# A change to a kernel

A Trainium2 kernel in raw Bass. Each change is traced through the code before it is run; then its result is given, and at the end why.

## The inputs

From the reference program:

~~~python
kernel_name = 'mk_adj_preln_d2_adj_r2_c246d4'
~~~

The reference program's inputs, by name, type and shape:

~~~text
x: float32 [32, 256, 512]
adj: float32 [256, 256]
L0_gnn_W_lang: float32 [512, 512]
L0_gnn_W_grav: float32 [512, 512]
L0_gnn_W_V: float32 [512, 512]
L0_gnn_W_O: float32 [512, 512]
L0_gnn_gate_logit: float32 []
L0_gnn_log_sigma: float32 []
L1_gnn_bias: float32 [512]
~~~

## The kernel

This version passes the check below.

~~~python
from contextlib import ExitStack
import concourse.bass as bass
from concourse import mybir
F32 = mybir.dt.float32
F32R = mybir.dt.float32r
ALU = mybir.AluOpType
ACT = mybir.ActivationFunctionType
P = 128
LN_EPS = 1e-5
EPS = 1e-8
def adjacency_block(nc, x, adj, w_lang_t, w_grav_t, w_v, w_o_t, gate_logit, log_sigma, bias, out):
    B, N, D = x.shape
    DC = D // P
    NC = N // P
    GP = 2
    C = GP * NC
    PAIRS = B // GP
    assert (D, N) == (512, 256) and PAIRS % 2 == 0 and PAIRS >= 4 and DC == C == 4
    x_pairs = x.rearrange("(p g) (k r) d -> p r (g k) d", g=GP, r=P)
    out_pairs = out.rearrange("(p g) (k r) d -> p r (g k) d", g=GP, r=P)
    with ExitStack() as ctx:
        def sb(name, shape, dt=F32):
            return ctx.enter_context(nc.sbuf_tensor(name, shape, dt))
        def hi_lo(name, shape):
            return [sb(name + "_hi", shape, F32R), sb(name + "_lo", shape, F32R)]
        def sem(name):
            return ctx.enter_context(nc.semaphore(name))
        ring = [ctx.enter_context(nc.psum_tensor(f"ring{j}", [P, 512], F32)) for j in range(3)]
        rows = ctx.enter_context(nc.psum_tensor("rows", [P, GP, N], F32))
        gram = [[ctx.enter_context(nc.psum_tensor(f"gram{b}{k}", [P, 2, N], F32)) for k in range(NC)] for b in range(GP)]
        flat = lambda bank: bank[:].rearrange("p k n -> p (k n)")
        k_turned = [gram[b][0] for b in range(GP)]
        L, G = 0, 1
        PLACES = [(name, j) for name in ("yl_lo", "yg_lo", "x1_ready", "v_lo") for j in range(4)]
        TURNS_AND_OUTPUTS = [("hT_lo", 0), ("hT_lo", 1), ("out_ready", 0), ("hT_lo", 2), ("out_ready", 1), ("hT_lo", 3),
                             ("out_ready", 2), ("out_ready", 3)]
        H_TURNED = {0: (gram[0][0], 0), 1: (gram[0][1], 0), 3: (gram[1][0], 1)}
        PLACES += [place for place in TURNS_AND_OUTPUTS if place[0] != "hT_lo" or place[1] not in H_TURNED]
        assert len(PLACES) % 3 == 0
        def place_of(name, j):
            return PLACES.index((name, j))
        ident = sb("ident", [P, P])
        ones = sb("ones", [P, P])
        ones_r = sb("ones_r", [P, P], F32R)
        neg_half = sb("neg_half", [P, C])
        adj_raw = sb("adj_raw", [P, NC, N])
        mask = sb("mask", [P, NC, N])
        adj2 = hi_lo("adj2", [P, NC, N])
        bias_b = sb("bias_b", [P, D])
        scal = sb("scal", [P, 12])
        GATE, LSIG, E_GATE, SIGMA, DEN, W_L, W_G, TWO_S2, INV, NEG_INV = range(10)
        a_form = [hi_lo("a_lang", [P, DC, D]), hi_lo("a_grav", [P, DC, D])]
        w_vo = hi_lo("w_vo", [P, DC, D]) + [sb("w_vo_half", [P, DC, D], F32R)]
        x_in = [sb(f"x_in{i}", [P, C, D]) for i in range(2)]
        x1 = sb("x1", [P, C, D])
        h = sb("h", [P, C, D])
        hT = hi_lo("hT", [P, DC, C * P])
        y = hi_lo("y", [P, 2, DC, C * P])
        v = hi_lo("v", [P, C, D])
        kernels = sb("kernels", [P, 2 * GP, NC * N])
        kl = [kernels[:, b].rearrange("p (k n) -> p k n", k=NC) for b in range(GP)]
        kg = [kernels[:, GP + b].rearrange("p (k n) -> p k n", k=NC) for b in range(GP)]
        q_sb = sb("q_sb", [P, C, 2 * N])
        kT = [hi_lo(f"kT{b}", [P, NC, N]) for b in range(GP)]
        h1s = hi_lo("h1s", [P, C, D])
        sq_b = sb("sq_b", [P, GP, N])
        unused = adj_raw[:].rearrange("p k n -> p (k n)").bitcast(mybir.dt.bfloat16).rearrange("p (a c n) -> p a c n", a=2, c=C)
        inexact = kT[0][0][:].rearrange("p k n -> p (k n)")
        most_inexact, is_inexact = sb("most_inexact", [1, 1]), sb("is_inexact", [1, 1], mybir.dt.int32)
        def col(name, n=C, dt=F32):
            return sb("c_" + name, [P, n], dt)
        st0, st1 = sb("st0", [P, C, 6]), sb("st1", [P, C, 6])
        mv0, mv1 = sb("mv0", [P, C, 2]), sb("mv1", [P, C, 2])
        ve0, rs0, nm0 = col("ve0"), col("rs0"), col("nm0")
        ve1, rs1, nm1 = col("ve1"), col("rs1"), col("nm1")
        nrm2, nrm2c, rn, sq = col("nrm2"), col("nrm2c"), col("rn"), col("sq")
        sum_l, sum_g = col("sum_l"), col("sum_g")
        deg_l, degc_l, inv_l, fac_l = col("deg_l"), col("degc_l"), col("inv_l"), col("fac_l")
        degc_g, inv_g, fac_g = col("degc_g"), col("inv_g"), col("fac_g")
        raw = [kernels, x1]
        raw_v, raw_o = x_in[1], q_sb
        wn = [[y[a][:, kind] for a in range(2)] for kind in range(2)]
        wv_s, wo_s = v, h1s
        names = """wait_carrier ld_x_0 ld_x_1 ld_x_2 ld_x_3 x_moved ld_adj ld_small ld_l_0 ld_l_1 ld_l_2 ld_l_3
            ld_g_0 ld_g_1 ld_g_2 ld_g_3 ld_wv ld_wo st_out_0 st_out_1 st_out_2 st_out_3
            c_inexact mm_inexact c_ident c_ones c_mask c_adj2 c_exp c_col
            mm_wt_l mm_wt_g wn_l_hi wn_l_lo wn_g_hi wn_g_lo mm_a_l mm_a_g a_l_hi a_l_lo a_g_hi a_g_lo
            a_l_twice a_g_twice mm_low_l mm_low_g a_l_low a_g_low
            c_wv_hi c_wv_lo c_wo_hi c_wo_lo mm_wvo c_vo_hi c_vo_lo c_vo_half
            stat0 var0 rstd0 norm0 h_ready mm_t hT_hi hT_lo
            mm_yl yl_hi yl_lo mm_yg yg_hi yg_lo mm_v v_hi v_lo
            mm_q q_copied mm_s dg_l dg_g nrm_c rn_ready mm_bcl kl_mask kl_sum
            mm_bcg sqb y_lin y_dist kg_exp kg_sum
            col_l col_g kg_scaled k_ready mm_kt kT_hi kT_lo
            mm_o x1_ready stat1 var1 rstd1 norm1 h1_f h1_hi h1_lo x1_bias mm_l out_ready""".split()
        S = {n: sem(n) for n in names}
        KIND = "lg"
        def after(eng, name, per, p, n):
            value = per * p + n
            if isinstance(value, int) and value <= 0:
                return
            eng.wait_ge(S[name], value)
        def standing_alone(eng):
            eng.sem_inc(S["wait_carrier"], 1)
        f = lambda t: t.bitcast(F32)
        def pairs(eng, one_pair, last_pair):
            one_pair(0, 0, first=True)
            later_pairs(eng, one_pair, last_pair)
        def later_pairs(eng, one_pair, last_pair):
            with eng.Fori(0, (PAIRS - 2) // 2) as turn:
                one_pair(2 * turn + 1, 1)
                one_pair(2 * turn + 2, 0)
            last_pair()
        def ring_bank(name, j):
            if name == "hT_lo" and j in H_TURNED:
                return flat(H_TURNED[j][0])
            return ring[place_of(name, j) % 3][:]
        GRAMS = [flat(gram[b][k]) for b in range(GP) for k in range(NC)]
        turned_bank = [GRAMS, [ring[0][:], ring[1][:], ring[2][:], flat(rows)]]
        low_banks = [(ring[0][:], ring[1][:]), (ring[2][:], flat(rows))]
        def low_place(kind, j):
            if j == 3:
                return low_banks[kind][0][:, 0:3 * P]
            return low_banks[kind][1][:, (j - 1) * P:(2 * j - 1) * P]
        LAST = PAIRS - 1
        LAST_BANKS = {
            ("x1_ready", 0): (flat(gram[0][1]), ("y_lin", GP, LAST, 1)),
            ("x1_ready", 1): (flat(gram[1][1]), ("y_lin", GP, LAST, 2)),
            ("x1_ready", 2): (flat(gram[0][0]), ("kT_lo", GP, LAST, 1)),
            ("x1_ready", 3): (flat(gram[1][0]), ("kT_lo", GP, LAST, 2)),
            ("out_ready", 0): (flat(rows), ("kl_sum", C, LAST, C)),
            ("out_ready", 1): (ring_bank("out_ready", 1), ("out_ready", C, LAST, 2)),
            ("out_ready", 2): (flat(gram[0][1]), ("x1_ready", C, LAST, 1)),
            ("out_ready", 3): (flat(gram[1][1]), ("x1_ready", C, LAST, 2)),
        }
        def is_last(q):
            return isinstance(q, int) and q == LAST
        def result_bank(name, j, q):
            return LAST_BANKS[name, j][0] if is_last(q) else ring_bank(name, j)
        def x1_of(q):
            return x_in[LAST % 2] if is_last(q) else x1
        def affine_h1(eng, q, cs=range(C), half=0):
            after(eng, "norm1", 1, q, half + 1)
            standing_alone(eng)
            for c in cs:
                eng.tensor_scalar(h[:, c, :], x1_of(q)[:, c, :], rs1[:, c:c + 1], nm1[:, c:c + 1],
                                  ALU.mult, ALU.add).then_inc(S["h1_f"], 1)
        block = ctx.enter_context(nc.Block())
        @block.sync
        def _(sp):
            def load(p, par, c):
                sp.dma_start(x_in[par][:, c, :], x_pairs[p][:, c, :]).then_inc(S[f"ld_x_{c}"], 16)
            by_rows = lambda w: w.rearrange("(c r) e -> r c e", r=P)
            for j in range(DC):
                e = slice(j * P, (j + 1) * P)
                sp.dma_start(raw[L][:, :, e], by_rows(w_lang_t)[:, :, e]).then_inc(S[f"ld_l_{j}"], 16)
            for j in range(DC):
                e = slice(j * P, (j + 1) * P)
                sp.dma_start(raw[G][:, :, e], by_rows(w_grav_t)[:, :, e]).then_inc(S[f"ld_g_{j}"], 16)
            for c in range(C):
                load(0, 0, c)
            sp.dma_start(raw_v[:], by_rows(w_v)).then_inc(S["ld_wv"], 16)
            sp.dma_start(raw_o[:], by_rows(w_o_t)).then_inc(S["ld_wo"], 16)
            sp.dma_start(adj_raw[:], by_rows(adj)).then_inc(S["ld_adj"], 16)
            sp.wait_ge(S["c_wv_lo"], 1)
            for c in range(C):
                load(1, 1, c)
            def store(q, c):
                after(sp, "out_ready", C, q + 1, c + 1)
                sp.dma_start(out_pairs[q][:, c, :], x1_of(q)[:, c, :]).then_inc(S[f"st_out_{c}"], 16)
            def one_pair(p, par, first=False):
                if not first:
                    for c in range(C):
                        after(sp, "x_moved", C, p - 1, c + 1)
                        load(p + 1, 1 - par, c)
                    for c in range(C):
                        store(p - 1, c)
            def last_pair():
                for q in (LAST - 1, LAST):
                    for c in range(C):
                        store(q, c)
            pairs(sp, one_pair, last_pair)
            for c in range(C):
                sp.wait_ge(S[f"st_out_{c}"], 16 + 16 * PAIRS)
        @block.tensor
        def _(pe):
            def product(dst, lhs, rhs, terms, then=None, passes=((0, 0), (0, 1), (1, 0))):
                for t in range(terms):
                    for a, b in passes:
                        mm = pe.matmul(dst, lhs(a, t), rhs(b, t), start=(t == 0 and (a, b) == passes[0]),
                                       stop=(t == terms - 1 and (a, b) == passes[-1]))
                if then is not None:
                    mm.then_inc(S[then], 1)
            def bank(reader, j, p, prior=None):
                place = place_of(reader, j)
                name, j = PLACES[(place - 3) % len(PLACES)]
                ahead = {"hT_lo": 1, "x1_ready": -1}.get(name, 0)
                if prior is not None:
                    after(pe, *prior)
                else:
                    after(pe, name, 4, p + ahead - (place < 3), j + 1)
                return ring[place % 3][:]
            def turn_weights(kind):
                for j in range(DC):
                    pe.wait_ge(S[f"ld_{KIND[kind]}_{j}"], 16)
                    for c in range(DC):
                        mm = pe.transpose(turned_bank[kind][j][:, c * P:(c + 1) * P], raw[kind][:, c, j * P:(j + 1) * P], ident[:])
                    mm.then_inc(S["mm_wt_" + KIND[kind]], 1)
            def form_rows(kind):
                pe.wait_ge(S[f"wn_{KIND[kind]}_lo"], DC)
                for i in range(DC):
                    if kind == G:
                        pe.wait_ge(S["a_l_lo"], i + 1)
                    product(GRAMS[i][:, i * P:D], lambda a, t: wn[kind][a][:, t, i * P:(i + 1) * P],
                            lambda a, t: wn[kind][a][:, t, i * P:D], DC, "mm_a_" + KIND[kind])
            def form_low(kind):
                pe.wait_ge(S[f"a_{KIND[kind]}_hi"], DC)
                for j in range(1, DC):
                    for i in range(j):
                        mm = pe.transpose(low_place(kind, j)[:, i * P:(i + 1) * P],
                                          f(a_form[kind][0][:, i, j * P:(j + 1) * P]), ident[:])
                    mm.then_inc(S["mm_low_" + KIND[kind]], 1)
            def turn_h_chunk(p, j):
                if j == 0:
                    after(pe, "h_ready", C, p + 1, C)
                if j in H_TURNED:
                    dst, b = flat(H_TURNED[j][0]), H_TURNED[j][1]
                    after(pe, "kl_mask", GP, p, b + 1)
                    after(pe, "y_lin", GP, p, b + 1)
                else:
                    dst = bank("hT_lo", j, p)
                for c in range(C):
                    mm = pe.transpose(dst[:, c * P:(c + 1) * P], h[:, c, j * P:(j + 1) * P], ident[:])
                mm.then_inc(S["mm_t"], 1)
            def project_y(p, kind, js=range(DC)):
                for j in js:
                    name = f"y{KIND[kind]}_lo"
                    dst = bank(name, j, p)
                    if kind == L and j == 0:
                        after(pe, "v_lo", C, p - 1, C)
                    if kind == L and j == 2:
                        after(pe, "hT_lo", DC, p, 3)
                    a_hi, a_lo = a_form[kind]
                    for t in range(DC):
                        if kind == L and j == 0:
                            after(pe, "hT_hi", DC, p, t + 1)
                        pe.matmul(dst, a_hi[:, t, j * P:(j + 1) * P], hT[0][:, t, :], start=(t == 0), stop=False)
                    for t in range(j + 1):
                        mm = pe.matmul(dst, a_lo[:, t, j * P:(j + 1) * P], hT[0][:, t, :], start=False, stop=(t == j))
                    mm.then_inc(S[f"mm_y{KIND[kind]}"], 1)
            def project_v(p, js, first):
                for j in js:
                    dst = bank("v_lo", j, p, ("c_vo_lo", 0, 0, DC) if first and j < 3 else None)
                    product(dst, lambda a, t: hT[a][:, t, j * P:(j + 1) * P], lambda b, t: w_vo[b][:, t, :], DC, "mm_v",
                            ((0, 0), (0, 1), (1, 2)))
            def gram_products(p, b):
                after(pe, "yl_lo", DC, p, DC)
                after(pe, "yg_lo", DC, p, DC)
                after(pe, "hT_lo", DC, p, DC)
                after(pe, "kT_lo", GP, p - 1, b + 1)
                at = slice(b * N, (b + 1) * N)
                for k in range(NC):
                    c = NC * b + k
                    product(gram[b][k][:], lambda a, t: hT[a][:, t, c * P:(c + 1) * P], lambda a, t: y[a][:, :, t, at], DC, "mm_q")
            def mirror(p, b):
                after(pe, "q_copied", C, p, NC * (b + 1))
                for k in range(NC):
                    for kind in (G, L):
                        for j in range(NC):
                            at = kind * N + k * P
                            mm = pe.matmul(gram[b][k][:, kind, j * P:(j + 1) * P], q_sb[:, NC * b + j, at:at + P], ident[:],
                                           is_transpose=True, start=False, stop=True, skip_group_check=True)
                mm.then_inc(S["mm_s"], 1)
            def spread(column, done):
                for c in range(C):
                    b, k = divmod(c, NC)
                    mm = pe.transpose(rows[:, b, k * P:(k + 1) * P], column[:, c:c + 1].to_broadcast([P, P]), ident[:])
                mm.then_inc(S[done], 1)
            def spread_squares(p, first=False):
                if first:
                    pe.wait_ge(S["c_inexact"], 2)
                after(pe, "kl_sum", C, p - 1, C)
                after(pe, "dg_g", C, p, C)
                spread(sq, "mm_bcg")
            def spread_norms(p):
                after(pe, "sqb", 1, p, 1)
                after(pe, "rn_ready", 1, p, 1)
                spread(rn, "mm_bcl")
            def turn_k(q, bs=range(GP)):
                for b in bs:
                    after(pe, "k_ready", GP, q, b + 1)
                    if not is_last(q):
                        after(pe, "hT_lo", DC, q + 1, 4 if b else 1)
                    for m in range(NC):
                        for k in range(NC):
                            mm = pe.transpose(k_turned[b][:, m, k * P:(k + 1) * P], kl[b][:, k, m * P:(m + 1) * P], ident[:])
                    mm.then_inc(S["mm_kt"], 1)
            def free_bank(name, j, p):
                if is_last(p) and (name, j) == ("out_ready", 3):
                    return bank(name, j, p, ("v_lo", C, p, 3))
                if not is_last(p - 1):
                    return bank(name, j, p)
                dst, read = LAST_BANKS[name, j]
                after(pe, *read)
                return dst
            def attend(p, js=range(C)):
                for j in js:
                    b, k = divmod(j, NC)
                    dst = free_bank("x1_ready", j, p)
                    after(pe, "kT_lo", GP, p - 1, b + 1)
                    after(pe, "v_lo", C, p - 1, NC * (b + 1))
                    product(dst, lambda a, t: kT[b][a][:, t, k * P:(k + 1) * P], lambda a, t: v[a][:, NC * b + t, :], NC, "mm_o")
            def convolve(p, j, passes):
                b, m = divmod(j, NC)
                dst = free_bank("out_ready", j, p)
                after(pe, "h1_lo", C, p - 1, NC * (b + 1))
                product(dst, lambda a, t: adj2[a][:, t, m * P:(m + 1) * P], lambda a, t: h1s[a][:, NC * b + t, :], NC, "mm_l", passes)
            def one_pair(p, par, first=False, passes=None):
                project_y(p, L)
                if first:
                    pe.wait_ge(S["c_inexact"], 1)
                    pe.matmul(flat(rows), ones_r[:], inexact, start=True, stop=True).then_inc(S["mm_inexact"], 1)
                    pe.wait_ge(S["a_g_lo"], DC)
                    pe.wait_ge(S["a_g_twice"], DC - 1)
                    project_y(p, G)
                    pe.wait_ge(S["c_wv_lo"], 1)
                    pe.wait_ge(S["c_wo_lo"], 1)
                    for j in range(DC):
                        dst = bank("x1_ready", j, p, ("c_vo_lo", 0, 0, 1) if j == 3 else None)
                        product(dst, lambda a, t: wv_s[a][:, t, j * P:(j + 1) * P], lambda b, t: wo_s[b][:, t, :], DC, "mm_wvo")
                else:
                    project_y(p, G, (0, 1, 2))
                    turn_k(p - 1)
                    project_y(p, G, (3,))
                    attend(p)
                gram_products(p, 0)
                gram_products(p, 1)
                mirror(p, 0)
                if first:
                    pe.wait_ge(S["c_vo_half"], DC)
                project_v(p, (0,), first)
                mirror(p, 1)
                project_v(p, (1,), first)
                spread_squares(p, first)
                project_v(p, (2,), first)
                spread_norms(p)
                project_v(p, (3,), first)
                for name, j in TURNS_AND_OUTPUTS:
                    if name == "hT_lo":
                        turn_h_chunk(p, j)
                    elif not first:
                        convolve(p, j, passes)
            def last_pair(passes):
                project_y(LAST, L)
                project_y(LAST, G, (0, 1, 2))
                turn_k(LAST - 1)
                project_y(LAST, G, (3,))
                attend(LAST, (0,))
                gram_products(LAST, 0)
                attend(LAST, (1,))
                gram_products(LAST, 1)
                mirror(LAST, 0)
                attend(LAST, (2,))
                mirror(LAST, 1)
                attend(LAST, (3,))
                project_v(LAST, (0,), False)
                spread_squares(LAST)
                project_v(LAST, (1,), False)
                spread_norms(LAST)
                project_v(LAST, (2, 3), False)
                turn_k(LAST)
                convolve(LAST, 0, passes)
                attend(PAIRS, (0, 1))
                convolve(LAST, 1, passes)
                attend(PAIRS, (2, 3))
                convolve(LAST, 2, passes)
                convolve(LAST, 3, passes)
                for j in range(C):
                    convolve(PAIRS, j, passes)
            pe.wait_ge(S["c_ident"], 2)
            turn_weights(L)
            turn_weights(G)
            form_rows(L)
            form_rows(G)
            form_low(L)
            for j in range(DC):
                pe.wait_ge(S["h_ready"], C)
                pe.wait_ge(S["a_g_lo"], j + 1)
                for c in range(C):
                    mm = pe.transpose(GRAMS[j][:, c * P:(c + 1) * P], h[:, c, j * P:(j + 1) * P], ident[:])
                mm.then_inc(S["mm_t"], 1)
            form_low(G)
            pe.wait_ge(S["c_ones"], 3)
            pe.wait_ge(S["a_l_twice"], DC - 1)
            pe.wait_ge(S["a_l_low"], DC - 1)
            pe.wait_ge(S["a_g_low"], DC - 1)
            one_pair(0, 0, first=True)
            def later(passes):
                later_pairs(pe, lambda p, par: one_pair(p, par, passes=passes), lambda: last_pair(passes))
            pe.wait_ge(S["c_inexact"], 3)
            flag = pe.value_load(is_inexact[0:1, 0:1])
            with pe.If(flag == 0):
                later(((0, 0), (0, 1)))
            with pe.Else():
                later(((0, 0), (0, 1), (1, 0)))
        @block.scalar
        def _(act):
            def round_hi(dst, src, done):
                act.activation(dst, src, ACT.Copy).then_inc(S[done], 1)
            def split_hi(p, made, place, dst, done, js=range(4)):
                for j in js:
                    after(act, made, 4, p, j + 1)
                    round_hi(dst[:, j, :], ring_bank(place, j), done)
            def split_y(p, kind, js):
                n = KIND[kind]
                split_hi(p, f"mm_y{n}", f"y{n}_lo", y[0][:, kind], f"y{n}_hi", js)
            def halve(p, made, bank, js=range(DC)):
                for j in js:
                    after(act, made, DC, p, j + 1)
                    act.activation(hT[0][:, j, :], bank(j), ACT.Copy, scale=0.5).then_inc(S["hT_hi"], 1)
            def normalise_h(p, par):
                after(act, "norm0", 1, p, 1)
                after(act, "mm_t", DC, p - 1, DC)
                if not (isinstance(p, int) and p < 2):
                    after(act, "h1_lo", C, p - 2, C)
                for c in range(C):
                    act.activation(h[:, c, :], x_in[par][:, c, :], ACT.Relu, bias=nm0[:, c:c + 1],
                                   scale=rs0[:, c:c + 1]).then_inc(S["h_ready"], 1)
            def normalise_h1(q, cs=range(C), half=0):
                after(act, "norm1", 1, q, half + 1)
                if is_last(q):
                    after(act, "mm_l", C, q - 1, cs[-1] + 1)
                for c in cs:
                    h1 = dict(bias=nm1[:, c:c + 1], scale=rs1[:, c:c + 1])
                    act.activation(h1s[0][:, c, :], x1_of(q)[:, c, :], ACT.Relu, **h1).then_inc(S["h1_hi"], 1)
                    if is_last(q) and half == 0:
                        act.activation(h[:, c, :], x1_of(q)[:, c, :], ACT.Relu, **h1).then_inc(S["h1_f"], 1)
            def copy_q(p, cs):
                for c in cs:
                    after(act, "mm_q", C, p, c + 1)
                    act.activation(q_sb[:, c, :], GRAMS[c], ACT.Copy).then_inc(S["q_copied"], 1)
            def copy_sq_rows(p):
                after(act, "mm_bcg", 1, p, 1)
                act.activation(sq_b[:], rows[:], ACT.Copy).then_inc(S["sqb"], 1)
            def clamp_distance(q, b):
                after(act, "y_lin", GP, q, b + 1)
                for k in range(NC):
                    c = NC * b + k
                    act.activation(kg[b][:, k, :], kg[b][:, k, :], ACT.Relu, bias=sq[:, c:c + 1]).then_inc(S["y_dist"], 1)
            def gauss(q, b):
                after(act, "y_dist", C, q, NC * (b + 1))
                act.activation(kg[b][:], kg[b][:], ACT.Exp, scale=scal[:, NEG_INV:NEG_INV + 1]).then_inc(S["kg_exp"], 1)
            def scale_g(q, b):
                after(act, "col_g", 3 * GP, q, 3 * (b + 1))
                for k in range(NC):
                    c = NC * b + k
                    act.activation(kg[b][:, k, :], kg[b][:, k, :], ACT.Copy, scale=fac_g[:, c:c + 1]).then_inc(S["kg_scaled"], 1)
            def kernel_hi(q, bs=range(GP)):
                for b in bs:
                    after(act, "mm_kt", GP, q, b + 1)
                    round_hi(kT[b][0][:], k_turned[b][:], "kT_hi")
            def turned_weights_hi(kind):
                for j in range(DC):
                    act.wait_ge(S["mm_wt_" + KIND[kind]], j + 1)
                    round_hi(wn[kind][0][:, j, :], turned_bank[kind][j], f"wn_{KIND[kind]}_hi")
            def form_hi(kind, rows_of_a):
                for i in rows_of_a:
                    act.wait_ge(S["mm_a_" + KIND[kind]], i + 1)
                    round_hi(a_form[kind][0][:, i, i * P:D], GRAMS[i][:, i * P:D], f"a_{KIND[kind]}_hi")
            def form_low(kind):
                for j in range(1, DC):
                    act.wait_ge(S["mm_low_" + KIND[kind]], max(j, 2))
                    round_hi(a_form[kind][0][:, j, 0:j * P], low_place(kind, j), f"a_{KIND[kind]}_low")
            turned_weights_hi(L)
            turned_weights_hi(G)
            form_hi(L, range(DC))
            form_hi(G, (0, 1))
            normalise_h(0, 0)
            form_hi(G, (2, 3))
            form_low(L)
            halve(0, "mm_t", lambda j: GRAMS[j])
            form_low(G)
            act.wait_ge(S["ld_small"], 48)
            act.activation(scal[:, E_GATE:E_GATE + 1], scal[:, GATE:GATE + 1], ACT.Exp, scale=-1.0).then_inc(S["c_exp"], 1)
            act.activation(scal[:, SIGMA:SIGMA + 1], scal[:, LSIG:LSIG + 1], ACT.Exp).then_inc(S["c_exp"], 1)
            def first_pair():
                split_y(0, L, (0, 1))
                act.wait_ge(S["ld_wv"], 16)
                round_hi(wv_s[0][:], raw_v[:], "c_wv_hi")
                split_y(0, L, (2, 3))
                act.wait_ge(S["ld_wo"], 16)
                round_hi(wo_s[0][:], raw_o[:], "c_wo_hi")
                split_y(0, G, range(DC))
                for j in range(DC):
                    act.wait_ge(S["mm_wvo"], j + 1)
                    round_hi(w_vo[0][:, j, :], ring_bank("x1_ready", j), "c_vo_hi")
                    act.activation(w_vo[2][:, j, :], ring_bank("x1_ready", j), ACT.Copy, scale=0.5).then_inc(S["c_vo_half"], 1)
                copy_q(0, range(C))
            def kernel_and_y(p):
                q = p - 1
                split_y(p, L, (0, 1))
                scale_g(q, 0)
                split_y(p, L, (2,))
                scale_g(q, 1)
                split_y(p, L, (3,))
                split_y(p, G, (0, 1, 2))
                kernel_hi(q)
                split_y(p, G, (3,))
            def one_pair(p, par, first=False):
                if first:
                    first_pair()
                else:
                    kernel_and_y(p)
                    copy_q(p, (0,))
                    normalise_h1(p - 1)
                    copy_q(p, (1, 2, 3))
                normalise_h(p + 1, 1 - par)
                split_hi(p, "mm_v", "v_lo", v[0], "v_hi", (0, 1))
                copy_sq_rows(p)
                clamp_distance(p, 0)
                clamp_distance(p, 1)
                split_hi(p, "mm_v", "v_lo", v[0], "v_hi", (2,))
                gauss(p, 0)
                gauss(p, 1)
                split_hi(p, "mm_v", "v_lo", v[0], "v_hi", (3,))
                halve(p + 1, "mm_t", lambda j: ring_bank("hT_lo", j))
            def last_pair():
                kernel_and_y(LAST)
                copy_q(LAST, range(C))
                split_hi(LAST, "mm_v", "v_lo", v[0], "v_hi", (0,))
                copy_sq_rows(LAST)
                for b in range(GP):
                    clamp_distance(LAST, b)
                    gauss(LAST, b)
                split_hi(LAST, "mm_v", "v_lo", v[0], "v_hi", (1,))
                normalise_h1(LAST - 1, (0,))
                scale_g(LAST, 0)
                split_hi(LAST, "mm_v", "v_lo", v[0], "v_hi", (2,))
                scale_g(LAST, 1)
                normalise_h1(LAST - 1, (1,))
                split_hi(LAST, "mm_v", "v_lo", v[0], "v_hi", (3,))
                kernel_hi(LAST)
                normalise_h1(LAST - 1, (2, 3))
                for b in range(GP):
                    normalise_h1(LAST, (NC * b, NC * b + 1), half=b)
            pairs(act, one_pair, last_pair)
        @block.vector
        def _(dve):
            def rest_lo(dst, src, hi, done):
                dve.tensor_tensor(dst, src, f(hi), ALU.subtract).then_inc(S[done], 1)
            def split_lo(p, made, place, dst, done, js=range(4)):
                for j in js:
                    after(dve, made, 4, p, j + 1)
                    rest_lo(dst[1][:, j, :], ring_bank(place, j), dst[0][:, j, :], done)
            def split_y(p, kind, js):
                n = KIND[kind]
                for j in js:
                    after(dve, f"y{n}_hi", DC, p, j + 1)
                    rest_lo(y[1][:, kind, j, :], ring_bank(f"y{n}_lo", j), y[0][:, kind, j, :], f"y{n}_lo")
            def twice_rest(p, bank, js=range(DC)):
                for j in js:
                    after(dve, "hT_hi", DC, p, j + 1)
                    dve.scalar_tensor_tensor(out=hT[1][:, j, :], in0=f(hT[0][:, j, :]), scalar=-2.0, in1=bank(j),
                                             op0=ALU.mult, op1=ALU.add).then_inc(S["hT_lo"], 1)
            def statistics(src, st, made, cs):
                for c in cs:
                    dve.bn_stats(st[:, c, :], src[:, c, :]).then_inc(S[made], 1)
            def load_statistics(p, par, cs):
                for c in cs:
                    after(dve, f"ld_x_{c}", 16, p, 16)
                    statistics(x_in[par], st0, "stat0", (c,))
            def mean_variance(p, st, mv, made, var, cs=range(C)):
                after(dve, made, C, p, cs[-1] + 1)
                standing_alone(dve)
                for c in cs:
                    dve.bn_aggr(mv[:, c, :], st[:, c, :]).then_inc(S[var], 1)
            def shift(p, mv, rs, nm, rstd, norm, cs=range(C), half=0):
                after(dve, rstd, 2, p, 2 * half + 2)
                at = slice(cs[0], cs[-1] + 1)
                dve.scalar_tensor_tensor(out=nm[:, at], in0=mv[:, at, 0], scalar=-1.0, in1=rs[:, at],
                                         op0=ALU.mult, op1=ALU.mult).then_inc(S[norm], 1)
            def diagonals(p, b):
                after(dve, "mm_s", GP, p, b + 1)
                for kind, dst, scale, done in ((G, sq, 0.5, "dg_g"), (L, nrm2, 1.0, "dg_l")):
                    for k in range(NC):
                        c = NC * b + k
                        dve.tensor_tensor_reduce(unused[:, kind, c, :], gram[b][k][:, kind, k * P:(k + 1) * P], ident[:], scale, 0.0,
                                                 ALU.mult, ALU.add, dst[:, c:c + 1]).then_inc(S[done], 1)
            def mask_cosine(p, b):
                for k in range(NC):
                    ins = dve.scalar_tensor_tensor(out=kl[b][:, k, :], in0=gram[b][k][:, L, :], scalar=0.0, in1=mask[:, k, :],
                                                   op0=ALU.max, op1=ALU.mult)
                ins.then_inc(S["kl_mask"], 1)
            def sum_cosine(p):
                after(dve, "mm_bcl", 1, p, 1)
                for c in range(C):
                    b, k = divmod(c, NC)
                    after(dve, "kl_mask", GP, p, b + 1)
                    dve.tensor_tensor_reduce(kl[b][:, k, :], kl[b][:, k, :], rows[:, b, :], 1.0, 0.0,
                                             ALU.mult, ALU.add, sum_l[:, c:c + 1]).then_inc(S["kl_sum"], 1)
            def factor_l(p):
                n = 4
                after(dve, "kl_sum", C, p, C)
                dve.tensor_tensor(deg_l[:], rn[:], sum_l[:], ALU.mult).then_inc(S["col_l"], 1)
                after(dve, "col_l", n, p, 1)
                dve.tensor_scalar(degc_l[:], deg_l[:], EPS, None, ALU.max).then_inc(S["col_l"], 1)
                after(dve, "col_l", n, p, 2)
                dve.reciprocal(inv_l[:], degc_l[:]).then_inc(S["col_l"], 1)
                after(dve, "col_l", n, p, 3)
                dve.scalar_tensor_tensor(out=fac_l[:], in0=inv_l[:], scalar=scal[:, W_L:W_L + 1], in1=rn[:],
                                         op0=ALU.mult, op1=ALU.mult).then_inc(S["col_l"], 1)
            def distance(q, b):
                after(dve, "sqb", 1, q, 1)
                for k in range(NC):
                    ins = dve.scalar_tensor_tensor(out=kg[b][:, k, :], in0=gram[b][k][:, G, :], scalar=-1.0, in1=sq_b[:, b, :],
                                                   op0=ALU.mult, op1=ALU.add)
                ins.then_inc(S["y_lin"], 1)
            def sum_gauss(q, b):
                after(dve, "kg_exp", GP, q, b + 1)
                cs = slice(NC * b, NC * b + NC)
                for k in range(NC):
                    c = NC * b + k
                    dve.tensor_tensor_reduce(kg[b][:, k, :], kg[b][:, k, :], mask[:, k, :], 1.0, 0.0,
                                             ALU.mult, ALU.add, sum_g[:, c:c + 1]).then_inc(S["kg_sum"], 1)
                n = 3 * GP
                after(dve, "kg_sum", C, q, NC * (b + 1))
                dve.tensor_scalar(degc_g[:, cs], sum_g[:, cs], EPS, None, ALU.max).then_inc(S["col_g"], 1)
                after(dve, "col_g", n, q, 3 * b + 1)
                dve.reciprocal(inv_g[:, cs], degc_g[:, cs]).then_inc(S["col_g"], 1)
                after(dve, "col_g", n, q, 3 * b + 2)
                dve.tensor_scalar(fac_g[:, cs], inv_g[:, cs], scal[:, W_G:W_G + 1], None, ALU.mult).then_inc(S["col_g"], 1)
            def mix(q, b):
                after(dve, "col_l", 4, q, 4)
                for k in range(NC):
                    c = NC * b + k
                    after(dve, "kg_scaled", C, q, c + 1)
                    ins = dve.scalar_tensor_tensor(out=kl[b][:, k, :], in0=kl[b][:, k, :], scalar=fac_l[:, c:c + 1],
                                                   in1=kg[b][:, k, :], op0=ALU.mult, op1=ALU.add)
                ins.then_inc(S["k_ready"], 1)
            def kernel_lo(q, bs=range(GP)):
                for b in bs:
                    after(dve, "kT_hi", GP, q, b + 1)
                    rest_lo(kT[b][1][:], k_turned[b][:], kT[b][0][:], "kT_lo")
            def residual(q, cs=range(C)):
                x1 = x1_of(q)
                for c in cs:
                    after(dve, "mm_o", C, q, c + 1)
                    if not is_last(q):
                        after(dve, "x_moved", C, q, c + 1)
                    dve.tensor_tensor(x1[:, c, :], x1[:, c, :], result_bank("x1_ready", c, q), ALU.add).then_inc(S["x1_ready"], 1)
                    after(dve, "x1_ready", C, q, c + 1)
                    statistics(x1, st1, "stat1", (c,))
            def split_h1(q, cs=range(C)):
                for c in cs:
                    after(dve, "h1_f", C, q, c + 1)
                    after(dve, "h1_hi", C, q, c + 1)
                    dve.scalar_tensor_tensor(out=h1s[1][:, c, :], in0=h[:, c, :], scalar=0.0, in1=f(h1s[0][:, c, :]),
                                             op0=ALU.max, op1=ALU.subtract).then_inc(S["h1_lo"], 1)
            def finish(q, cs=range(C)):
                x1 = x1_of(q)
                for c in cs:
                    after(dve, "x1_bias", C, q, c + 1)
                    after(dve, "mm_l", C, q, c + 1)
                    dve.tensor_tensor(x1[:, c, :], x1[:, c, :], result_bank("out_ready", c, q), ALU.add).then_inc(S["out_ready"], 1)
            def square_adj():
                dve.wait_ge(S["ld_adj"], 16)
                squares = sq_b[:].rearrange("p b n -> p (b n)")
                dve.tensor_tensor(squares, adj_raw[:], adj_raw[:], ALU.mult).then_inc(S["c_adj2"], 1)
                dve.wait_ge(S["c_adj2"], 1)
                dve.tensor_copy(adj2[0][:], squares).then_inc(S["c_adj2"], 1)
                dve.wait_ge(S["c_adj2"], 2)
                rest_lo(adj2[1][:], squares, adj2[0][:], "c_adj2")
                dve.wait_ge(S["c_adj2"], 3)
                dve.tensor_scalar(inexact, f(adj2[1][:]).rearrange("p k n -> p (k n)"), 0.0, None, ALU.not_equal).then_inc(S["c_inexact"], 1)
            def scalars():
                s = lambda i: scal[:, i:i + 1]
                dve.wait_ge(S["c_exp"], 2)
                steps = [
                    lambda: dve.tensor_scalar(s(DEN), s(E_GATE), 1.0, None, ALU.add),
                    lambda: dve.reciprocal(s(W_L), s(DEN)),
                    lambda: dve.tensor_scalar(s(W_G), s(W_L), -1.0, 1.0, ALU.mult, ALU.add),
                    lambda: dve.scalar_tensor_tensor(out=s(TWO_S2), in0=s(SIGMA), scalar=2.0, in1=s(SIGMA), op0=ALU.mult, op1=ALU.mult),
                    lambda: dve.reciprocal(s(INV), s(TWO_S2)),
                    lambda: dve.tensor_scalar(s(NEG_INV), s(INV), -1.0, None, ALU.mult),
                ]
                for n, step in enumerate(steps):
                    step().then_inc(S["c_col"], 1)
                    dve.wait_ge(S["c_col"], n + 1)
            def turned_weights_lo(kind):
                for j in range(DC):
                    dve.wait_ge(S[f"wn_{KIND[kind]}_hi"], j + 1)
                    rest_lo(wn[kind][1][:, j, :], turned_bank[kind][j], wn[kind][0][:, j, :], f"wn_{KIND[kind]}_lo")
            def form_lo(kind):
                n = KIND[kind]
                for i in range(DC):
                    dve.wait_ge(S[f"a_{n}_hi"], i + 1)
                    rest_lo(a_form[kind][1][:, i, i * P:D], GRAMS[i][:, i * P:D], a_form[kind][0][:, i, i * P:D], f"a_{n}_lo")
                for i in range(DC - 1):
                    dve.wait_ge(S[f"a_{n}_lo"], i + 1)
                    right = a_form[kind][1][:, i, (i + 1) * P:D]
                    dve.tensor_scalar(right, f(right), 2.0, None, ALU.mult).then_inc(S[f"a_{n}_twice"], 1)
            dve.sem_inc(S["out_ready"], C)
            for c in range(C):
                dve.sem_inc(S[f"st_out_{c}"], 16)
            dve.memset(ones[:], 1.0).then_inc(S["c_ones"], 1)
            dve.memset(neg_half[:], -0.5).then_inc(S["c_ones"], 1)
            dve.wait_ge(S["c_ones"], 1)
            dve.tensor_copy(ones_r[:], ones[:]).then_inc(S["c_ones"], 1)
            turned_weights_lo(L)
            turned_weights_lo(G)
            load_statistics(0, 0, range(C))
            mean_variance(0, st0, mv0, "stat0", "var0")
            shift(0, mv0, rs0, nm0, "rstd0", "norm0")
            form_lo(L)
            form_lo(G)
            twice_rest(0, lambda j: GRAMS[j])
            def first_pair():
                square_adj()
                split_y(0, L, (0, 1))
                dve.wait_ge(S["c_wv_hi"], 1)
                rest_lo(wv_s[1][:], raw_v[:], wv_s[0][:], "c_wv_lo")
                split_y(0, L, (2, 3))
                scalars()
                dve.wait_ge(S["mm_inexact"], 1)
                dve.tensor_reduce(most_inexact[:], rows[0:1].rearrange("p a n -> p (a n)"), mybir.AxisListType.X,
                                  ALU.max).then_inc(S["c_inexact"], 1)
                dve.wait_ge(S["c_inexact"], 2)
                dve.tensor_copy(is_inexact[:], most_inexact[:]).then_inc(S["c_inexact"], 1)
                dve.wait_ge(S["c_wo_hi"], 1)
                rest_lo(wo_s[1][:], raw_o[:], wo_s[0][:], "c_wo_lo")
                split_y(0, G, range(DC))
                for j in range(DC):
                    dve.wait_ge(S["c_vo_half"], j + 1)
                    rest_lo(w_vo[1][:, j, :], ring_bank("x1_ready", j), w_vo[0][:, j, :], "c_vo_lo")
                load_statistics(1, 1, range(C))
                mean_variance(1, st0, mv0, "stat0", "var0")
                shift(1, mv0, rs0, nm0, "rstd0", "norm0")
                dve.wait_ge(S["c_mask"], 2)
            def kernel_and_y(p):
                q = p - 1
                split_y(p, L, (0,))
                sum_gauss(q, 0)
                split_y(p, L, (1,))
                sum_gauss(q, 1)
                split_y(p, L, (2, 3))
                mix(q, 0)
                mix(q, 1)
                split_y(p, G, (0, 1, 2))
                kernel_lo(q)
                split_y(p, G, (3,))
            def one_pair(p, par, first=False):
                q = p - 1
                if first:
                    first_pair()
                else:
                    kernel_and_y(p)
                    residual(q)
                    mean_variance(q, st1, mv1, "stat1", "var1")
                    load_statistics(p + 1, 1 - par, range(C))
                    shift(q, mv1, rs1, nm1, "rstd1", "norm1")
                    mean_variance(p + 1, st0, mv0, "stat0", "var0")
                    split_h1(q, (0, 1))
                    shift(p + 1, mv0, rs0, nm0, "rstd0", "norm0")
                    split_h1(q, (2, 3))
                diagonals(p, 0)
                mask_cosine(p, 0)
                split_lo(p, "v_hi", "v_lo", v, "v_lo", (0,))
                diagonals(p, 1)
                mask_cosine(p, 1)
                split_lo(p, "v_hi", "v_lo", v, "v_lo", (1,))
                distance(p, 0)
                distance(p, 1)
                split_lo(p, "v_hi", "v_lo", v, "v_lo", (2,))
                sum_cosine(p)
                factor_l(p)
                split_lo(p, "v_hi", "v_lo", v, "v_lo", (3,))
                for name, j in TURNS_AND_OUTPUTS:
                    if name == "hT_lo":
                        twice_rest(p + 1, lambda j: ring_bank("hT_lo", j), (j,))
                    elif not first:
                        finish(q, (j,))
            def last_pair():
                before = LAST - 1
                v_lo = lambda j: split_lo(LAST, "v_hi", "v_lo", v, "v_lo", (j,))
                kernel_and_y(LAST)
                residual(before, (0, 1))
                diagonals(LAST, 0)
                mask_cosine(LAST, 0)
                residual(before, (2,))
                diagonals(LAST, 1)
                mask_cosine(LAST, 1)
                residual(before, (3,))
                mean_variance(before, st1, mv1, "stat1", "var1")
                v_lo(0)
                distance(LAST, 0)
                distance(LAST, 1)
                shift(before, mv1, rs1, nm1, "rstd1", "norm1")
                v_lo(1)
                sum_cosine(LAST)
                factor_l(LAST)
                sum_gauss(LAST, 0)
                v_lo(2)
                sum_gauss(LAST, 1)
                mix(LAST, 0)
                mix(LAST, 1)
                split_h1(before, (0, 1))
                v_lo(3)
                kernel_lo(LAST)
                residual(LAST, (0, 1))
                mean_variance(LAST, st1, mv1, "stat1", "var1", (0, 1))
                split_h1(before, (2, 3))
                shift(LAST, mv1, rs1, nm1, "rstd1", "norm1", (0, 1), 0)
                finish(before, (0,))
                residual(LAST, (2, 3))
                mean_variance(LAST, st1, mv1, "stat1", "var1", (2, 3))
                split_h1(LAST, (0,))
                finish(before, (1,))
                split_h1(LAST, (1,))
                finish(before, (2,))
                shift(LAST, mv1, rs1, nm1, "rstd1", "norm1", (2, 3), 1)
                affine_h1(dve, LAST, (2, 3), 1)
                split_h1(LAST, (2,))
                finish(before, (3,))
                split_h1(LAST, (3,))
                finish(LAST)
            pairs(dve, one_pair, last_pair)
        @block.gpsimd
        def _(pool):
            def rstd(p, mv, ve, rs, var, done, cs=range(C), half=0):
                at = slice(cs[0], cs[-1] + 1)
                after(pool, var, C, p, cs[-1] + 1)
                standing_alone(pool)
                pool.tensor_scalar(ve[:, at], mv[:, at, 1], LN_EPS, None, ALU.add).then_inc(S[done], 1)
                after(pool, done, 2, p, 2 * half + 1)
                pool.tensor_tensor(rs[:, at], ve[:, at], neg_half[:, at], ALU.pow).then_inc(S[done], 1)
            def rstd_twice(p):
                after(pool, "var0", C, p, C)
                standing_alone(pool)
                pool.tensor_scalar(ve0[:], mv0[:, :, 1], LN_EPS, 0.25, ALU.add, ALU.mult).then_inc(S["rstd0"], 1)
                after(pool, "rstd0", 2, p, 1)
                pool.tensor_tensor(rs0[:], ve0[:], neg_half[:], ALU.pow).then_inc(S["rstd0"], 1)
            def add_bias(q, cs=range(C)):
                x1 = x1_of(q)
                for c in cs:
                    after(pool, "h1_lo", C, q, c + 1)
                    pool.tensor_tensor(x1[:, c, :], x1[:, c, :], bias_b[:], ALU.add).then_inc(S["x1_bias"], 1)
            def inverse_norms(p):
                after(pool, "dg_l", C, p, C)
                standing_alone(pool)
                pool.tensor_scalar(nrm2c[:], nrm2[:], 2.0 * EPS * EPS, None, ALU.max).then_inc(S["nrm_c"], 1)
                after(pool, "nrm_c", 1, p, 1)
                after(pool, "col_l", 4, p - 1, 4)
                pool.tensor_tensor(rn[:], nrm2c[:], neg_half[:], ALU.pow).then_inc(S["rn_ready"], 1)
            def move_x(q, par):
                for c in range(C):
                    after(pool, f"st_out_{c}", 16, q, 16)
                    if c == 0:
                        after(pool, "h_ready", C, q, C)
                    standing_alone(pool)
                    pool.tensor_copy(x1[:, c, :], x_in[par][:, c, :]).then_inc(S["x_moved"], 1)
            pool.memset(ident[:], 0.0).then_inc(S["c_ident"], 1)
            pool.wait_ge(S["c_ident"], 1)
            pool.affine_select(out=ident[:], in_=ident[:], compare_op=ALU.not_equal, fill=1.0, base=0,
                               pattern=[[-1, P]], channel_multiplier=1).then_inc(S["c_ident"], 1)
            pool.dma_start(scal[:, GATE:GATE + 1], gate_logit.to_broadcast([P, 1])).then_inc(S["ld_small"], 16)
            pool.dma_start(scal[:, LSIG:LSIG + 1], log_sigma.to_broadcast([P, 1])).then_inc(S["ld_small"], 16)
            pool.dma_start(bias_b[:], bias.unsqueeze(0).broadcast_to([P, D])).then_inc(S["ld_small"], 16)
            pool.wait_ge(S["c_ones"], 2)
            rstd_twice(0)
            pool.wait_ge(S["ld_adj"], 16)
            for k in range(NC):
                pool.affine_select(out=mask[:, k, :], in_=adj_raw[:, k, :], compare_op=ALU.not_equal, fill=0.0,
                                   base=k * P, pattern=[[-1, N]], channel_multiplier=1).then_inc(S["c_mask"], 1)
            def one_pair(p, par, first=False):
                q = p - 1
                if not first:
                    move_x(q, 1 - par)
                    rstd(q, mv1, ve1, rs1, "var1", "rstd1")
                rstd_twice(p + 1)
                if not first:
                    affine_h1(pool, q)
                inverse_norms(p)
                if not first:
                    add_bias(q)
            def last_pair():
                before = LAST - 1
                move_x(before, 0)
                inverse_norms(LAST)
                rstd(before, mv1, ve1, rs1, "var1", "rstd1")
                affine_h1(pool, before)
                add_bias(before, (0, 1))
                rstd(LAST, mv1, ve1, rs1, "var1", "rstd1", (0, 1), half=0)
                add_bias(before, (2, 3))
                rstd(LAST, mv1, ve1, rs1, "var1", "rstd1", (2, 3), half=1)
                add_bias(LAST)
            pairs(pool, one_pair, last_pair)
def kernel(**inputs):
    import numpy as _np
    import concourse.bacc as _bacc
    from concourse.bass_utils import run_bass_kernel_spmd as _run
    arrays = {
        "x": inputs["x"],
        "adj": inputs["adj"],
        "w_lang_t": _np.asarray(inputs["L0_gnn_W_lang"]).T,
        "w_grav_t": _np.asarray(inputs["L0_gnn_W_grav"]).T,
        "w_v": inputs["L0_gnn_W_V"],
        "w_o_t": _np.asarray(inputs["L0_gnn_W_O"]).T,
        "gate_logit": _np.asarray(inputs["L0_gnn_gate_logit"]).reshape(1, 1),
        "log_sigma": _np.asarray(inputs["L0_gnn_log_sigma"]).reshape(1, 1),
        "bias": inputs["L1_gnn_bias"],
    }
    nc = _bacc.Bacc("TRN2", target_bir_lowering=False, num_devices=1)
    arrays = {name: _np.ascontiguousarray(a) for name, a in arrays.items()}
    args = [nc.dram_tensor("in_" + name, a.shape, F32, kind="ExternalInput").ap() for name, a in arrays.items()]
    out = nc.dram_tensor("out", arrays["x"].shape, F32, kind="ExternalOutput").ap()
    adjacency_block(nc, *args, out)
    r = _run(nc, [{"in_" + name: a for name, a in arrays.items()}], core_ids=[0])
    return r.results[0]["out"]
~~~

## The check

Each version is built for the chip and then run in the instruction-level simulator with its race detector on. The run must end, and the outputs must be finite and agree with the reference within bounds. A version can fail by a data race, a semaphore race, a deadlock, NaN or inf, wrong values, a read of memory that it has not written, or a refusal by the build. The simulator fills memory that was never written with NaN and refuses most reads of bytes that still belong to an earlier tile.

## Change 1, to the kernel above

~~~diff
--- before.py
+++ after.py
@@ -36,6 +36,9 @@
                              ("out_ready", 2), ("out_ready", 3)]
         H_TURNED = {0: (gram[0][0], 0), 1: (gram[0][1], 0), 3: (gram[1][0], 1)}
         PLACES += [place for place in TURNS_AND_OUTPUTS if place[0] != "hT_lo" or place[1] not in H_TURNED]
+        Y_SPARE = {("yl_lo", 3): (gram[1][1], ("y_lin", GP, -1, GP)), ("yg_lo", 1): (gram[0][1], ("hT_lo", DC, 0, 2)),
+                   ("yg_lo", 3): (gram[1][1], ("yl_lo", DC, 0, DC))}
+        PLACES = [place for place in PLACES if place not in Y_SPARE]
         assert len(PLACES) % 3 == 0
         def place_of(name, j):
             return PLACES.index((name, j))
@@ -114,6 +117,8 @@
         def ring_bank(name, j):
             if name == "hT_lo" and j in H_TURNED:
                 return flat(H_TURNED[j][0])
+            if (name, j) in Y_SPARE:
+                return flat(Y_SPARE[name, j][0])
             return ring[place_of(name, j) % 3][:]
         GRAMS = [flat(gram[b][k]) for b in range(GP) for k in range(NC)]
         turned_bank = [GRAMS, [ring[0][:], ring[1][:], ring[2][:], flat(rows)]]
@@ -235,7 +240,12 @@
             def project_y(p, kind, js=range(DC)):
                 for j in js:
                     name = f"y{KIND[kind]}_lo"
-                    dst = bank(name, j, p)
+                    if (name, j) in Y_SPARE:
+                        dst = ring_bank(name, j)
+                        reader, per, pair, n = Y_SPARE[name, j][1]
+                        after(pe, reader, per, p + pair, n)
+                    else:
+                        dst = bank(name, j, p)
                     if kind == L and j == 0:
                         after(pe, "v_lo", C, p - 1, C)
                     if kind == L and j == 2:
~~~

### Trace

1. The hunks, in order.
   - Hunk 1 adds `Y_SPARE`. `yl_lo` 3 goes to `gram[1][1]` behind `y_lin`, `yg_lo` 1 to `gram[0][1]` behind `hT_lo`, and `yg_lo` 3 to `gram[1][1]` behind `yl_lo`. All three leave `PLACES`.
   - Hunk 2 makes `ring_bank` return the gram bank for those names.
   - Hunk 3 makes `project_y` use that bank and the listed wait instead of `bank(...)`.

2. Does the ring still divide? The old list has 16 + 5 = 21 places and the new one 18, so the assert holds. New places are yl0, yl1, yl2, yg0, yg2 (0-4), x1_ready 0-3 (5-8), v_lo 0-3 (9-12), out0, hT2, out1, out2, out3 (13-17). From x1_ready onward every place drops by 3, so those ring banks are unchanged: x1_ready on 2,0,1,2 and v_lo on 0,1,2,0. yg0 moves to ring 0 and yg2 to ring 1.

3. Are the predecessors right? yg0 waits for yl0 (`yl_lo` 4p+1), yg2 for yl1 (4p+2), x1_ready 0 for yl2 (4p+3), x1_ready 1 for yg0 (`yg_lo` 4p+1), x1_ready 2 for yg2 (4p+3). Each is the last reader of its ring bank. In pair 0 the w_vo products take the same places, and j == 3 waits for `c_vo_lo` 1, which frees ring 2. Closed.

4. `yg_lo` 1 on `gram[0][1]` waits for `hT_lo` at 4p+2. In a later pair chunk 1 was turned there, and the Vector read `twice_rest` raises that count. In pair 0 the preamble put chunk 1 on `GRAMS[1]`, the same bank, so count 2 covers it. The ScalarE read precedes, since `twice_rest` waits for `hT_hi`. Closed by ("hT_lo", DC, 0, 2).

5. `yg_lo` 3 on `gram[1][1]` waits for `yl_lo` 4p+4, the Vector read of yl3, itself behind `yl_hi`. `gram_products` then waits for `yl_lo` and `yg_lo` at 4p+4 before either gram bank is rewritten. Closed.

6. `yl_lo` 3 in a middle pair, p = 1: the wait is `y_lin` 2·0+2 = 2, raised by `distance(0, 1)`, the last reader of `gram[1][1]`. `diagonals` and `mask_cosine` come earlier on Vector, and `hT_lo` 3 is turned into `gram[1][0]`, another bank. At p = LAST the same wait serves, and attend(PAIRS) reaches that bank only later. Closed for p ≥ 1.

7. `yl_lo` 3 at p = 0: the value is 2·(-1)+2 = 0, and `after` returns on `value <= 0`, so no wait is emitted. What was in `gram[1][1]`? It is `GRAMS[3]`, since GRAMS lists [0][0], [0][1], [1][0], [1][1]. The preamble transposes h chunk 3 into `GRAMS[j]` with j = 3. Its readers are ScalarE `halve(0, "mm_t", ...)`, raising `hT_hi` to 4, and Vector `twice_rest(0, lambda j: GRAMS[j])`, raising `hT_lo` to 4.

8. Does another wait of TensorE cover both reads? Before the pair stand `c_ones` 3, `a_l_twice` 3, `a_l_low` 3 and `a_g_low` 3. The Vector increments among these precede `twice_rest` in its stream, and the low ones come from ScalarE, which waits for no `hT_lo`. In the pair, yl0 waits for `hT_hi` 1 to 4: this covers the ScalarE read only. yl0, yl1 and yl2 get `out_ready` values -2, -1 and 0, all skipped. yl2 waits for `hT_lo` 3, which the chunk 2 instruction supplies. Chunk 3's read of `in1=bank(j)` is a later instruction with no wait from TensorE on it.

9. Did the old code have the cover? yl3 sat at place 3 and waited for `yl_lo` 1. Vector raises this in `split_y(0, L, (0, 1))`, after `twice_rest` chunk 3 and the completion waits in `square_adj`. That wait goes with the new branch. The first `hT_lo` 4 on TensorE is in `gram_products(0, 0)`, after the new write.

10. Could timing hide it? Seven matmuls of yl2 lie between `hT_lo` 3 and yl3, so the Vector read may well end first, but nothing orders it. The Trainium skill says TensorE writing and VectorE reading one PSUM bank and quadrant at once raises `PSUM_COLLISION`, and asks for a semaphore guard by bank. The write also covers all 512 columns being read.

11. Deadlock check: `y_lin` of p-1 is raised before Vector enters pair p, and `hT_lo` 4p+2 in pair p-1. yl3's readers wait only for `mm_yl` (ScalarE) and `yl_hi` (Vector). No cycle.

12. Forecast: the one open fault is TensorE's first yl3 write to `gram[1][1]` in pair 0 against Vector's chunk 3 `twice_rest` read. It is unordered on every schedule, so the race detector should report it. Values would probably come out right otherwise.

Verdict before the run: it fails with a data race (chance of passing: 8 in 100).

### Result

The version failed with a data race.

~~~text
PsumBankConflict: PSUM bank conflict (core 0): PE WRITE(gram11) and the earlier DVE READ(gram11) both use PSUM bank 7, partitions 0-31, and nothing orders them: the earlier instruction is DVE instruction #38 and engine PE is only synchronized with DVE instructions through #37.
Prior Instruction I-3293 : DVE TensorScalarPtr wait:S[hT_hi]>=4 out=[dt.float32r@hT_lo_set+1536:[[2048, 128], [1, 512]]] in=[dt.float32@hT_hi_set+1536:[[2048, 128], [1, 512]], -2, dt.float32@gram11_set:[[512, 128], [1, 512]]] op0=AluOpType.mult reverse0=False op1=AluOpType.add reverse1=False apply_transpose=False is_tensor_scalar_addr=False is_scalar_tensor_tensor=True is_tensor_tensor_scan=False negate_second_output=False  update:S[hT_lo]++1
Current Instruction I-443 :  PE Matmult out=[dt.float32@gram11_set:[[512, 128], [1, 512]]] in=[dt.float32r@hT_hi_set:[[2048, 128], [1, 512]], dt.float32r@a_lang_hi_set+384:[[2048, 128], [1, 128]]] start_tensor_calc=True stop_tensor_calc=False tile_size=(128, 128) tile_position=(0, 0) 
~~~

## Trying a fix

Steps 7 to 9 and 12 found this: PE I-443 starts yl3 in gram11 and nothing orders it after DVE #38, I-3293, chunk 3 of `twice_rest`, which reads it; PE is synchronized through #37 only. The repair can supply `hT_lo` 4 before that matmul; widening the existing `hT_lo` wait gives it.

~~~diff
--- before.py
+++ after.py
@@ -249,6 +249,6 @@
                     if kind == L and j == 0:
                         after(pe, "v_lo", C, p - 1, C)
-                    if kind == L and j == 2:
-                        after(pe, "hT_lo", DC, p, 3)
+                    if kind == L and j >= 2:
+                        after(pe, "hT_lo", DC, p, j + 1)
                     a_hi, a_lo = a_form[kind]
                     for t in range(DC):
~~~

yl3 now waits for `hT_lo` 4p+4, raised by the reported DVE read in pair 0, while `y_lin` still guards later pairs. Those four increments come from the preamble or from the previous pair's streams, none of which needs yl3, so no cycle appears. The next `hT_lo` increment follows later TensorE transposes. The recounted ring predecessors, including those of the last pair, hold; a second fault hidden behind this one is the remaining risk. Chance of passing: 91 in 100.

The patched version passed the check.

The run confirms that `hT_lo` 4p+4 before yl3 closes the unordered write and that no second fault showed; the patched version was not run on a chip. It cures the fault. For pair 1 it adds order: `y_lin` 2 already frees `gram[1][1]`, so any overlap of yl3 with the chunk 3 read is given up. From pair 2 on, yl2's `out_ready` 4p already comes after that read.

## Why change 1 failed

The deciding rule is in the message and a skill page: a TensorE write and a Vector read of one bank and quadrant must be ordered. Before the change yl3 stood in the ring behind `yl_lo` 1, and `gram[1][1]` was rewritten only after `gram_products` waited for `hT_lo` 4. On a chip an overlap would raise `PSUM_COLLISION`, and the read could return wrong data; this was not run.

The trace in hindsight. Steps 7 and 8 decided it, and they hold: the wait value 0 is dropped, and `hT_lo` 3 leaves the chunk 3 read uncovered. Recounted: 18 places; predecessor waits -2, -1 and 0 for yl0, yl1 and yl2; seven matmuls (4 + 3) of yl2. The patched version settles the doubts on the ring places and on the other two spare entries within the check, since it keeps both unchanged. The trace named no second fault, and none showed. Step 10's remark that the read may well end first stays a timing estimate that no run shows.

To carry over. When a matmul output moves to another PSUM bank, evaluate its new wait for the first pair: where the value is 0 or less and `after` emits nothing, find the preamble's last reader of that bank on each engine and the TensorE wait that covers it.
